# A change to a kernel

A Trainium2 kernel in raw Bass. Each change is traced through the code before it is run; then its result is given, and at the end why.

## The inputs

From the reference program:

~~~python
kernel_name = 'mk_rec_standalone_d1_rec_r8_21c91a'
~~~

The reference program's inputs, by name, type and shape:

~~~text
r_dense: float32 [512, 13]
r_sparse_idx: int32 [512, 26]
L0_rec_emb_tables: float32 [26, 12500, 64]
L0_rec_dw1: float32 [13, 64]
L0_rec_db1: float32 [64]
L0_rec_dw2: float32 [64, 64]
L0_rec_db2: float32 [64]
L0_rec_ow1: float32 [2079, 512]
L0_rec_ob1: float32 [512]
L0_rec_ow2: float32 [512, 256]
L0_rec_ob2: float32 [256]
L0_rec_ow3: float32 [256, 128]
L0_rec_ob3: float32 [128]
L0_rec_ow4: float32 [128, 1]
L0_rec_ob4: float32 [1]
~~~

## The kernel

This version passes the check below.

~~~python
from contextlib import ExitStack
import concourse.bass as bass
from concourse import mybir
B = 512
NF = 26
V = 12500
D = 64
ND = 13
NE = NF + 1
H1, H2, H3 = 512, 256, 128
P = 128
TILES = B // P
FIELD_CHUNKS = NF // 2
QUAD = 32
SLOTS = 7
QUAD_SLOTS = [6, 6, 7, 7]
PLACES = 4 * SLOTS
DENSE_PLACE = SLOTS - 1
IDLE_PLACE = 2 * SLOTS - 1
SPARSE_PLACES = [SLOTS * q + s for q in range(4) for s in range(QUAD_SLOTS[q])]
ONES_ROW = PLACES
CHUNKS = FIELD_CHUNKS + SLOTS
W_FIRST = 4
W_GROUP = 2
W_GROUPS = CHUNKS // W_GROUP
W_RING = 5
FREE_AT = {0: 4, 8: 8, 16: 12, 24: 13}
BANK_FROM = [0, 72, P]
AHEAD = 5
LAYER2_AT = {9: (0, 1), 11: (2,)}
LAG = 2
FIRST, LAST = 0, TILES - 1
DENSE_X, DENSE_W1, DENSE_W2, DENSE_B1, DENSE_B2 = 0, B, B + D, B + 2 * D, B + 2 * D + 1
DENSE_COLS = B + 2 * D + 2
IDENT, OW2, OW3 = 0, P, P + 4 * H2
OW4 = OW3 + 2 * H3
OB2, OB3, OB4 = OW4 + 1, OW4 + 3, OW4 + 4
SMALL_COLS = OW4 + 5
F32 = mybir.dt.float32
F32R = mybir.dt.float32r
I32 = mybir.dt.int32
ACT = mybir.ActivationFunctionType
ALU = mybir.AluOpType
def build(nc, idx, tables, dense_pack, small_pack, w1, out):
    with ExitStack() as ctx:
        def sb(name, shape, dt=F32):
            return ctx.enter_context(nc.sbuf_tensor(name, shape, dt))
        def ps(name, shape):
            return ctx.enter_context(nc.psum_tensor(name, shape, F32))
        def sem(name):
            return ctx.enter_context(nc.semaphore(name))
        idx_raw = sb("idx_raw", [P, TILES, NF], I32)
        idx_wrap = sb("idx_wrap", [P, TILES, NF], I32)
        idx_pos = sb("idx_pos", [P, TILES, NF], I32)
        table_base = sb("table_base", [P, TILES, NF], I32)
        rows = sb("rows", [P, TILES, NF], I32)
        tile_rows = sb("tile_rows", [P, 2, NF], I32)
        gathered = sb("gathered", [P, NF, D])
        dense_sb = sb("dense_sb", [D, DENSE_COLS])
        small = sb("small", [P, SMALL_COLS])
        dense_h = sb("dense_h", [D, B])
        dense_emb = sb("dense_emb", [D, B])
        w_raw = sb("w_raw", [P, W_RING, W_GROUP, H1])
        w_hi = sb("w_hi", [P, CHUNKS, H1], F32R)
        w_lo = sb("w_lo", [P, CHUNKS, H1], F32R)
        emb = sb("emb", [P, PLACES, P])
        x_hi = sb("x_hi", [P, FIELD_CHUNKS, P], F32R)
        x_lo = sb("x_lo", [P, FIELD_CHUNKS, P], F32R)
        pairs = sb("pairs", [P, SLOTS, P])
        p_hi = sb("p_hi", [P, SLOTS, P], F32R)
        p_lo = sb("p_lo", [P, SLOTS, P], F32R)
        z1 = sb("z1", [P, H1])
        z1t = sb("z1t", [P, H1 // P, P])
        z2t = sb("z2t", [P, H2 // P, P])
        z3t = sb("z3t", [P, P])
        y = sb("y", [1, B])
        ident = small[:, IDENT:IDENT + P]
        ow2 = small[:, OW2:OW2 + 4 * H2].rearrange("p (k n) -> p k n", k=4)
        ow3 = small[:, OW3:OW3 + 2 * H3].rearrange("p (k n) -> p k n", k=2)
        ow4 = small[:, OW4:OW4 + 1]
        turned = [ps(f"turned{i}", [P, 512]) for i in range(2)]
        acc = ps("acc", [P, H1])
        inter = [ps(f"inter{i}", [P, 512]) for i in range(2)]
        bank_a, bank_b, bank_c = (ps(f"bank_{x}", [P, 512]) for x in "abc")
        dense_mm1, dense_mm2 = bank_a[0:D, :], bank_b[0:D, :]
        z1_turned = [bank_a[:, 0:P], bank_b[:, 0:P], bank_c[:, 0:2 * P]]
        z2_ps = [bank_a[:, 0:P], bank_b[:, 0:P]]
        z3_ps = inter[0][:, 0:P]
        y_ps = inter[1][0:1, 0:P]
        idx_in = sem("idx_in")
        base_made = sem("base_made")
        idx_step = sem("idx_step")
        rows_ready = sem("rows_ready")
        rows_done = sem("rows_done")
        dense_in = sem("dense_in")
        small_in = sem("small_in")
        w_in = [sem(f"w_in{i}") for i in range(W_RING)]
        w_hi_done = sem("w_hi_done")
        w_lo_done = sem("w_lo_done")
        dense_mm = sem("dense_mm")
        dense_act = sem("dense_act")
        ones_set = sem("ones_set")
        chunk_in = [sem(f"chunk_in{c}") for c in range(FIELD_CHUNKS)]
        chunk_free = sem("chunk_free")
        hi_done = sem("hi_done")
        raw_done = sem("raw_done")
        pool_went_on = sem("pool_went_on")
        pe_went_on = sem("pe_went_on")
        lo_done = sem("lo_done")
        dense_placed = sem("dense_placed")
        inter_done = sem("inter_done")
        moved_act = sem("moved_act")
        moved_dve = sem("moved_dve")
        p_hi_done = sem("p_hi_done")
        p_lo_done = sem("p_lo_done")
        acc_done = sem("acc_done")
        z1_done = sem("z1_done")
        z1_turn = sem("z1_turn")
        z1t_done = sem("z1t_done")
        z2_mm = sem("z2_mm")
        z2_act = sem("z2_act")
        z2_dve = sem("z2_dve")
        z3_mm = sem("z3_mm")
        z3_act = sem("z3_act")
        y_mm = sem("y_mm")
        y_done = sem("y_done")
        y_out = sem("y_out")
        block = ctx.enter_context(nc.Block())
        SPLIT_SLOTS = [(0, 1), (1, 4), (4, SLOTS)]
        PARTS = len(SPLIT_SLOTS)
        Z1_STEPS = [(0, 1), (1, 2), (2, 4)]
        STEPS = len(Z1_STEPS)
        LAYER2_STEPS = [[(0, 0)], [(0, 1), (1, 0), (1, 1)], [(0, 2), (0, 3), (1, 2), (1, 3)]]
        def place(s):
            return SPARSE_PLACES[s]
        def move(copy, k, quads):
            b0, b1 = BANK_FROM[k:k + 2]
            for j in quads:
                for q in range(4):
                    top = QUAD_SLOTS[q]
                    src = inter[k][QUAD * j:QUAD * j + PLACES, 0:(b1 - b0) // 4 * PLACES] \
                        .rearrange("p (n g) -> p n g", g=PLACES)[:, :, SLOTS * q:SLOTS * q + top]
                    dst = pairs[QUAD * q:QUAD * q + PLACES, 0:top, b0:b1] \
                        .rearrange("p s (n j) -> p n s j", j=4)[:, :, :, j]
                    last = copy(dst, src)
            return last
        @block.sync
        def _(sp):
            sp.dma_start(idx_raw[:], idx).then_inc(idx_in, 16)
            for g in range(W_GROUPS):
                if g >= W_RING:
                    sp.wait_ge(w_lo_done, g - W_RING + 1)
                sp.dma_start(w_raw[:, g % W_RING], w1[:, g * W_GROUP:(g + 1) * W_GROUP, :]) \
                  .then_inc(w_in[g % W_RING], 16)
            sp.wait_ge(y_done, TILES)
            sp.dma_start(out, y[:]).then_inc(y_out, 16)
            sp.wait_ge(y_out, 16)
        @block.gpsimd
        def _(pool):
            nc.gpsimd.iota(table_base[:], pattern=[[0, TILES], [V, NF]], base=0,
                           channel_multiplier=0).then_inc(base_made, 1)
            with pool.Fori(0, TILES // 2) as pair:
                for half in range(2):
                    t = pair * 2 + half
                    pool.wait_ge(rows_ready, t + 1)
                    for s in range(NF):
                        c = s // 2
                        if s in FREE_AT:
                            pool.wait_ge(chunk_free, t * FIELD_CHUNKS + FREE_AT[s])
                            pool.sem_inc(pool_went_on, 1)
                        pool.indirect_dma_start(
                            out=gathered[:, s, :], out_offset=None, in_=tables,
                            in_offset=bass.IndirectOffsetOnAxis(ap=tile_rows[:, half, s:s + 1], axis=0),
                        ).then_inc(chunk_in[c], 16)
        @block.tensor
        def _(pe):
            pe.sem_inc(chunk_free, FIELD_CHUNKS)
            pe.wait_ge(dense_in, 16)
            nc.tensor.matmul(dense_mm1, dense_sb[0:ND, DENSE_W1:DENSE_W1 + D],
                             dense_sb[0:ND, DENSE_X:DENSE_X + B], start=True, stop=True).then_inc(dense_mm, 1)
            pe.wait_ge(dense_act, 1)
            nc.tensor.matmul(dense_mm2, dense_sb[:, DENSE_W2:DENSE_W2 + D],
                             dense_h[:], start=True, stop=True).then_inc(dense_mm, 1)
            pe.wait_ge(small_in, 16)
            def product_hi(hi, chunk, first=False):
                nc.tensor.matmul(acc[:], hi, w_hi[:, chunk, :], start=first, stop=False)
                nc.tensor.matmul(acc[:], hi, w_lo[:, chunk, :], start=False, stop=False)
            def product_lo(lo, chunk, last=False):
                return nc.tensor.matmul(acc[:], lo, w_hi[:, chunk, :], start=False, stop=last)
            def turn(t, c):
                pe.wait_ge(chunk_in[c], t * 32 + 32)
                if c >= 2:
                    pe.wait_ge(raw_done, t * NF + 2 * (c - 1))
                nc.tensor.transpose(turned[c % 2][:, 0:P], gathered[:, 2 * c:2 * c + 2, :]
                                    .rearrange("p f d -> p (f d)"), ident).then_inc(chunk_free, 1)
            def field_product(t, c):
                pe.wait_ge(lo_done, t * FIELD_CHUNKS + c + 1)
                product_hi(x_hi[:, c, :], c, first=(c == 0))
                product_lo(x_lo[:, c, :], c)
            def interactions(t):
                pe.wait_ge(raw_done, (t + 1) * NF)
                pe.wait_ge(dense_placed, t + 1)
                pe.sem_inc(pe_went_on, 1)
                for k in range(2):
                    for b in range(BANK_FROM[k], BANK_FROM[k + 1]):
                        j, n = b % 4, (b - BANK_FROM[k]) // 4
                        mm = nc.tensor.matmul(inter[k][QUAD * j:QUAD * j + PLACES, n * PLACES:(n + 1) * PLACES],
                                              emb[0:D, :, b], emb[0:D, :, b], start=True, stop=True)
                    mm.then_inc(inter_done, 1)
            def pair_product(t, part):
                pe.wait_ge(p_hi_done, t * PARTS + part + 1)
                for s in range(*SPLIT_SLOTS[part]):
                    product_hi(p_hi[:, s, :], FIELD_CHUNKS + s)
                pe.wait_ge(p_lo_done, t * PARTS + part + 1)
                for s in range(*SPLIT_SLOTS[part]):
                    mm = product_lo(p_lo[:, s, :], FIELD_CHUNKS + s, last=(s == SLOTS - 1))
                if part == PARTS - 1:
                    mm.then_inc(acc_done, 1)
            def z1_to_features(t):
                for step, (k0, k1) in enumerate(Z1_STEPS):
                    pe.wait_ge(z1_done, t * STEPS + step + 1)
                    for k in range(k0, k1):
                        mm = nc.tensor.transpose(z1_turned[step][:, (k - k0) * P:(k - k0 + 1) * P],
                                                 z1[:, k * P:(k + 1) * P], ident)
                    mm.then_inc(z1_turn, 1)
            def layer2(t, steps=range(STEPS)):
                for step in steps:
                    pe.wait_ge(z1t_done, t * STEPS + step + 1)
                    for m, k in LAYER2_STEPS[step]:
                        mm = nc.tensor.matmul(z2_ps[m], ow2[:, k, m * P:(m + 1) * P],
                                              z1t[:, k, :], start=(k == 0), stop=(k == H1 // P - 1))
                        if k == H1 // P - 1:
                            mm.then_inc(z2_mm, 1)
            def layer3(t):
                pe.wait_ge(z2_act, t + 1)
                nc.tensor.matmul(z3_ps, ow3[:, 0, :], z2t[:, 0, :], start=True, stop=False)
                pe.wait_ge(z2_dve, t + 1)
                nc.tensor.matmul(z3_ps, ow3[:, 1, :], z2t[:, 1, :], start=False, stop=True) \
                  .then_inc(z3_mm, 1)
            def layer4(t):
                pe.wait_ge(z3_act, t + 1)
                nc.tensor.matmul(y_ps, ow4, z3t[:], start=True, stop=True).then_inc(y_mm, 1)
            for c in range(AHEAD):
                turn(0, c)
            for c in range(AHEAD):
                pe.wait_ge(w_lo_done, c // W_GROUP + 1)
                field_product(0, c)
            pe.wait_ge(w_lo_done, W_GROUPS)
            def tile(t, first=False, last=False):
                for c in range(AHEAD, FIELD_CHUNKS):
                    turn(t, c)
                    if c - LAG >= AHEAD:
                        field_product(t, c - LAG)
                    if last and c in LAYER2_AT:
                        layer2(t - 1, LAYER2_AT[c])
                held = FIELD_CHUNKS - (2 if last else 1)
                for c in range(FIELD_CHUNKS - LAG, held):
                    field_product(t, c)
                interactions(t)
                for c in range(held, FIELD_CHUNKS):
                    field_product(t, c)
                if not first and not last:
                    layer2(t - 1)
                for part in range(PARTS):
                    if not last:
                        turn(t + 1, part)
                    pair_product(t, part)
                if not last:
                    turn(t + 1, PARTS)
                if not first:
                    layer3(t - 1)
                z1_to_features(t)
                if not last:
                    field_product(t + 1, 0)
                    for c in range(PARTS + 1, AHEAD):
                        turn(t + 1, c)
                    field_product(t + 1, 1)
                if not first:
                    layer4(t - 1)
                if not last:
                    for c in range(2, AHEAD):
                        field_product(t + 1, c)
            tile(FIRST, first=True)
            with pe.Fori(FIRST + 1, LAST) as t:
                tile(t)
            tile(LAST, last=True)
            layer2(LAST)
            layer3(LAST)
            layer4(LAST)
        @block.scalar
        def _(act):
            act.dma_start(dense_sb[:], dense_pack).then_inc(dense_in, 16)
            act.dma_start(small[:], small_pack).then_inc(small_in, 16)
            act.wait_ge(dense_mm, 1)
            nc.scalar.activation(dense_h[:], dense_mm1, ACT.Relu,
                                 bias=dense_sb[:, DENSE_B1:DENSE_B1 + 1]).then_inc(dense_act, 1)
            act.wait_ge(dense_mm, 2)
            nc.scalar.activation(dense_emb[:], dense_mm2, ACT.Relu,
                                 bias=dense_sb[:, DENSE_B2:DENSE_B2 + 1]).then_inc(dense_act, 1)
            def weights_hi(g):
                act.wait_ge(w_in[g % W_RING], 16 * (g // W_RING + 1))
                nc.scalar.activation(w_hi[:, g * W_GROUP:(g + 1) * W_GROUP, :], w_raw[:, g % W_RING],
                                     ACT.Copy).then_inc(w_hi_done, 1)
            for g in range(W_FIRST):
                weights_hi(g)
            act.wait_ge(small_in, 16)
            def raw(t, c):
                bank = turned[c % 2]
                act.wait_ge(chunk_free, t * FIELD_CHUNKS + FIELD_CHUNKS + c + 1)
                nc.scalar.activation(emb[:, place(2 * c), :], bank[:, 0:P], ACT.Copy).then_inc(raw_done, 1)
                nc.scalar.activation(emb[0:D, place(2 * c + 1), :], bank[D:P, 0:P], ACT.Copy) \
                  .then_inc(raw_done, 1)
            def moves(t):
                for k in range(2):
                    act.wait_ge(inter_done, t * 2 + k + 1)
                    move(lambda dst, src: nc.scalar.activation(dst, src, ACT.Copy), k, (0, 1)) \
                        .then_inc(moved_act, 1)
                act.wait_ge(moved_act, t * 2 + 2)
                act.wait_ge(moved_dve, t * 2 + 2)
            def pairs_hi(part):
                part = slice(*SPLIT_SLOTS[part])
                nc.scalar.activation(p_hi[:, part, :], pairs[:, part, :], ACT.Copy).then_inc(p_hi_done, 1)
            def z1_relu(t):
                act.wait_ge(acc_done, t + 1)
                for k0, k1 in Z1_STEPS:
                    nc.scalar.activation(z1[:, k0 * P:k1 * P], acc[:, k0 * P:k1 * P], ACT.Relu).then_inc(z1_done, 1)
            def z2_relu(t):
                act.wait_ge(z2_mm, t * 2 + 1)
                nc.scalar.activation(z2t[:, 0, :], z2_ps[0], ACT.Relu,
                                     bias=small[:, OB2:OB2 + 1]).then_inc(z2_act, 1)
            def z3_relu(t):
                act.wait_ge(z3_mm, t + 1)
                nc.scalar.activation(z3t[:], z3_ps, ACT.Relu,
                                     bias=small[:, OB3:OB3 + 1]).then_inc(z3_act, 1)
            def tile(t, first=False, last=False):
                for c in range(AHEAD, FIELD_CHUNKS):
                    raw(t, c)
                    if last and c == FIELD_CHUNKS - 1:
                        z2_relu(t - 1)
                moves(t)
                for part in range(PARTS):
                    pairs_hi(part)
                if not first and not last:
                    z2_relu(t - 1)
                if not last:
                    for c in range(PARTS):
                        raw(t + 1, c)
                z1_relu(t)
                if not first:
                    z3_relu(t - 1)
                if not last:
                    for c in range(PARTS, AHEAD):
                        raw(t + 1, c)
            for c in range(AHEAD):
                raw(0, c)
            for g in range(W_FIRST, W_GROUPS):
                weights_hi(g)
            tile(FIRST, first=True)
            with act.Fori(FIRST + 1, LAST) as t:
                tile(t)
            tile(LAST, last=True)
            z2_relu(LAST)
            z3_relu(LAST)
        @block.vector
        def _(dve):
            dve.wait_ge(idx_in, 16)
            def row_numbers(n, tiles, to, done):
                nc.vector.tensor_scalar(idx_wrap[:, tiles, :], idx_raw[:, tiles, :], 0, V, ALU.is_lt, ALU.mult) \
                  .then_inc(idx_step, 1)
                dve.wait_ge(idx_step, n + 1)
                nc.vector.scalar_tensor_tensor(idx_pos[:, tiles, :], idx_raw[:, tiles, :], -V,
                                               idx_wrap[:, tiles, :], ALU.max, ALU.add).then_inc(idx_step, 1)
                dve.wait_ge(idx_step, n + 2)
                dve.wait_ge(base_made, 1)
                nc.vector.scalar_tensor_tensor(to, idx_pos[:, tiles, :], V - 1, table_base[:, tiles, :],
                                               ALU.min, ALU.add).then_inc(done, 1)
            row_numbers(0, slice(0, 1), tile_rows[:, 0:1, :], rows_ready)
            row_numbers(2, slice(1, TILES), rows[:, 1:TILES, :], rows_done)
            nc.vector.memset(pairs[:], 1.0).then_inc(ones_set, 1)
            nc.vector.memset(emb[:, IDLE_PLACE, :], 0.0).then_inc(ones_set, 1)
            def weights_lo(g):
                dve.wait_ge(w_hi_done, g + 1)
                part = slice(g * W_GROUP, (g + 1) * W_GROUP)
                nc.vector.tensor_tensor(w_lo[:, part, :], w_raw[:, g % W_RING], w_hi[:, part, :],
                                        ALU.subtract).then_inc(w_lo_done, 1)
            for g in range(W_FIRST):
                weights_lo(g)
            dve.wait_ge(dense_act, 2)
            dve.wait_ge(ones_set, 2)
            dve.wait_ge(small_in, 16)
            def dense_place(t):
                tile = bass.ds(t * P, P)
                if t is not FIRST:
                    dve.wait_ge(p_lo_done, t * PARTS)
                nc.vector.tensor_copy(emb[0:D, DENSE_PLACE, :], dense_emb[:, tile])
                nc.vector.tensor_copy(pairs[0:D, SLOTS - 1, :], dense_emb[:, tile]).then_inc(dense_placed, 1)
            def split(t, c):
                x = emb[:, place(2 * c), :]
                dve.wait_ge(raw_done, t * NF + 2 * c + 1)
                nc.vector.tensor_copy(x_hi[:, c, :], x).then_inc(hi_done, 1)
                dve.wait_ge(hi_done, t * FIELD_CHUNKS + c + 1)
                nc.vector.tensor_tensor(x_lo[:, c, :], x, x_hi[:, c, :], ALU.subtract).then_inc(lo_done, 1)
            def moves(t):
                for k in range(2):
                    dve.wait_ge(inter_done, t * 2 + k + 1)
                    move(nc.vector.tensor_copy, k, (2, 3)).then_inc(moved_dve, 1)
            def pairs_lo(t, part):
                dve.wait_ge(p_hi_done, t * PARTS + part + 1)
                part = slice(*SPLIT_SLOTS[part])
                nc.vector.tensor_tensor(p_lo[:, part, :], pairs[:, part, :], p_hi[:, part, :],
                                        ALU.subtract).then_inc(p_lo_done, 1)
            def z1_features(t):
                for step, (k0, k1) in enumerate(Z1_STEPS):
                    dve.wait_ge(z1_turn, t * STEPS + step + 1)
                    nc.vector.tensor_copy(z1t[:, k0:k1, :], z1_turned[step].rearrange("p (k b) -> p k b", b=P)) \
                      .then_inc(z1t_done, 1)
            def z2_relu(t):
                dve.wait_ge(z2_mm, t * 2 + 2)
                nc.vector.tensor_scalar(z2t[:, 1, :], z2_ps[1], small[:, OB2 + 1:OB2 + 2], 0.0,
                                        ALU.add, ALU.max).then_inc(z2_dve, 1)
            def outputs(t):
                dve.wait_ge(y_mm, t + 1)
                nc.vector.tensor_scalar(y[:, bass.ds(t * P, P)], y_ps, small[0:1, OB4:OB4 + 1], None,
                                        ALU.add).then_inc(y_done, 1)
            def next_rows(t):
                nc.vector.tensor_copy(tile_rows[:, bass.ds((t + 1) % 2, 1), :], rows[:, bass.ds(t + 1, 1), :]) \
                  .then_inc(rows_ready, 1)
            def tile(t, first=False, last=False):
                if not last:
                    next_rows(t)
                for c in range(AHEAD, FIELD_CHUNKS):
                    split(t, c)
                    if last and c == FIELD_CHUNKS - 1:
                        z2_relu(t - 1)
                moves(t)
                for part in range(PARTS):
                    pairs_lo(t, part)
                if not first and not last:
                    z2_relu(t - 1)
                if not last:
                    dense_place(t + 1)
                    for c in range(PARTS):
                        split(t + 1, c)
                z1_features(t)
                if not last:
                    split(t + 1, PARTS)
                if not first:
                    outputs(t - 1)
                if not last:
                    for c in range(PARTS + 1, AHEAD):
                        split(t + 1, c)
            dense_place(FIRST)
            for c in range(AHEAD):
                split(0, c)
            for g in range(W_FIRST, W_GROUPS):
                weights_lo(g)
            dve.wait_ge(rows_done, 1)
            tile(FIRST, first=True)
            with dve.Fori(FIRST + 1, LAST) as t:
                tile(t)
            tile(LAST, last=True)
            z2_relu(LAST)
            outputs(LAST)
def lay_out(inputs):
    import numpy as np
    def given(name):
        return np.asarray(inputs[name])
    ow1 = given("L0_rec_ow1")
    w1 = np.zeros((P, CHUNKS, H1), ow1.dtype)
    fields = ow1[D:NE * D].reshape(FIELD_CHUNKS, P, H1)
    w1[:, 0:FIELD_CHUNKS] = fields.transpose(1, 0, 2)
    places = [DENSE_PLACE, *SPARSE_PLACES]
    for g in range(1, NE):
        q, slot = divmod(places[g], SLOTS)
        for f in range(g):
            pair = NE * D + f * NE - f * (f + 1) // 2 + g - f - 1
            w1[QUAD * q + places[f], FIELD_CHUNKS + slot] = ow1[pair]
    w1[0:D, CHUNKS - 1] = ow1[0:D]
    w1[ONES_ROW, FIELD_CHUNKS] = given("L0_rec_ob1")
    dense_pack = np.zeros((D, DENSE_COLS), ow1.dtype)
    dense_pack[0:ND, DENSE_X:DENSE_X + B] = given("r_dense").T
    dense_pack[0:ND, DENSE_W1:DENSE_W1 + D] = given("L0_rec_dw1")
    dense_pack[:, DENSE_W2:DENSE_W2 + D] = given("L0_rec_dw2")
    dense_pack[:, DENSE_B1] = given("L0_rec_db1")
    dense_pack[:, DENSE_B2] = given("L0_rec_db2")
    small = np.zeros((P, SMALL_COLS), ow1.dtype)
    small[:, IDENT:IDENT + P] = np.eye(P, dtype=ow1.dtype)
    small[:, OW2:OW2 + 4 * H2] = given("L0_rec_ow2").reshape(4, P, H2).transpose(1, 0, 2).reshape(P, -1)
    small[:, OW3:OW3 + 2 * H3] = given("L0_rec_ow3").reshape(2, P, H3).transpose(1, 0, 2).reshape(P, -1)
    small[:, OW4:OW4 + 1] = given("L0_rec_ow4")
    small[:, OB2:OB2 + 2] = given("L0_rec_ob2").reshape(2, P).T
    small[:, OB3] = given("L0_rec_ob3")
    small[0, OB4] = given("L0_rec_ob4")[0]
    idx = given("r_sparse_idx").reshape(TILES, P, NF).transpose(1, 0, 2)
    return {
        "idx": np.ascontiguousarray(idx),
        "tables": given("L0_rec_emb_tables").reshape(NF * V, D),
        "dense_pack": dense_pack,
        "small_pack": small,
        "w1": w1,
    }
def kernel(**inputs):
    import concourse.bacc as bacc
    from concourse.bass_utils import run_bass_kernel_spmd
    nc = bacc.Bacc("TRN2", target_bir_lowering=False, num_devices=1)
    arrays = lay_out(inputs)
    args = [nc.dram_tensor(name, a.shape, mybir.dt.from_np(a.dtype), kind="ExternalInput").ap()
            for name, a in arrays.items()]
    out = nc.dram_tensor("out", (1, B), F32, kind="ExternalOutput").ap()
    build(nc, *args, out)
    got = run_bass_kernel_spmd(nc, [arrays], core_ids=[0])
    return got.results[0]["out"].reshape(B, 1)
~~~

## The check

Each version is built for the chip and then run in the instruction-level simulator with its race detector on. The run must end, and the outputs must be finite and agree with the reference within bounds. A version can fail by a data race, a semaphore race, a deadlock, NaN or inf, wrong values, a read of memory that it has not written, or a refusal by the build. The simulator fills memory that was never written with NaN and refuses most reads of bytes that still belong to an earlier tile.

## Change 1, to the kernel above

~~~diff
--- before.py
+++ after.py
@@ -104,6 +104,7 @@
         chunk_free = sem("chunk_free")
         hi_done = sem("hi_done")
         raw_done = sem("raw_done")
+        last_raw = sem("last_raw")
         pool_went_on = sem("pool_went_on")
         pe_went_on = sem("pe_went_on")
         lo_done = sem("lo_done")
@@ -198,7 +199,11 @@
                 product_hi(x_hi[:, c, :], c, first=(c == 0))
                 product_lo(x_lo[:, c, :], c)
             def interactions(t):
-                pe.wait_ge(raw_done, (t + 1) * NF)
+                if t is LAST:
+                    pe.wait_ge(last_raw, 1)
+                    pe.wait_ge(raw_done, (t + 1) * NF - 1)
+                else:
+                    pe.wait_ge(raw_done, (t + 1) * NF)
                 pe.wait_ge(dense_placed, t + 1)
                 pe.sem_inc(pe_went_on, 1)
                 for k in range(2):
@@ -308,6 +313,8 @@
                 bank = turned[c % 2]
                 act.wait_ge(chunk_free, t * FIELD_CHUNKS + FIELD_CHUNKS + c + 1)
                 nc.scalar.activation(emb[:, place(2 * c), :], bank[:, 0:P], ACT.Copy).then_inc(raw_done, 1)
+                if t is LAST and c == FIELD_CHUNKS - 1:
+                    return
                 nc.scalar.activation(emb[0:D, place(2 * c + 1), :], bank[D:P, 0:P], ACT.Copy) \
                   .then_inc(raw_done, 1)
             def moves(t):
@@ -396,6 +403,9 @@
                 nc.vector.tensor_copy(pairs[0:D, SLOTS - 1, :], dense_emb[:, tile]).then_inc(dense_placed, 1)
             def split(t, c):
                 x = emb[:, place(2 * c), :]
+                if t is LAST and c == FIELD_CHUNKS - 1:
+                    dve.wait_ge(chunk_free, t * FIELD_CHUNKS + FIELD_CHUNKS + c + 1)
+                    nc.vector.tensor_copy(emb[0:D, place(2 * c + 1), :], turned[c % 2][D:P, 0:P]).then_inc(last_raw, 1)
                 dve.wait_ge(raw_done, t * NF + 2 * c + 1)
                 nc.vector.tensor_copy(x_hi[:, c, :], x).then_inc(hi_done, 1)
                 dve.wait_ge(hi_done, t * FIELD_CHUNKS + c + 1)
~~~

### Trace

1. The hunks, in order.
- Hunk 1 adds the semaphore `last_raw`.
- Hunk 2: for `t is LAST`, TensorE's `interactions` waits `last_raw >= 1` and `raw_done >= (t + 1) * NF - 1`.
- Hunk 3: ScalarE's `raw` skips its second copy for the last tile's chunk 12, along with one `raw_done` increment.
- Hunk 4: VectorE's `split` makes that copy, `turned[c % 2][D:P, 0:P]` to `emb[0:D, place(2 * c + 1), :]`, behind a `chunk_free` wait, and increments `last_raw`.

2. When do the new branches fire? `LAST = 3`, `FIELD_CHUNKS = 13`, so the case is t = 3, c = 12. Each engine calls `tile(LAST, last=True)`, which passes the object `LAST` itself, so `t is LAST` holds. In `tile(FIRST)` t is 0 and the lookahead calls have c below 5. Inside the `Fori` loops t is a loop value. The branches fire once per engine. The bank is `turned[0]` and the destination is `place(25)` = 21 + 6 = 27, inside `PLACES = 28`.

3. Do the `raw_done` counts still close? Tiles 0 to 2 give 78 increments. Tile 3 chunks 0 to 11 bring the count to 102, and the single remaining copy of chunk 12 brings it to 103.
- `interactions(3)` waits 4 * 26 - 1 = 103, which is the final value and needs every ScalarE increment.
- `split(3, 12)` waits 78 + 24 + 1 = 103.
- `turn(3, 12)` waits 78 + 22 = 100.
No wait asks for 104. `last_raw` has one increment and one wait for 1, so no other increment can meet it.

4. Is the new VectorE wait right? `pe.sem_inc(chunk_free, FIELD_CHUNKS)` starts the count at 13, and each transpose adds 1. `turn(3, 12)` is transpose number 39 + 13 = 52, giving 65. The new wait is 39 + 13 + 12 + 1 = 65, the last value the semaphore takes. The increment is attached to the transpose, so `turned[0][:, 0:P]` is complete when VectorE reads it. `turn(3, 12)` needs only `chunk_in[12]` and `raw_done >= 100`, neither of which depends on this copy. There is no cycle.

5. Can the write to `emb[0:D, 27, :]` overtake the previous tile's readers? Those are the matmuls of `interactions(2)`, issued before `turn(3, 12)`. The Trainium skill, page "PSUM — Partial Sum Buffer", states that matmuls complete in program order, so `chunk_free` at 65 covers them. VectorE has also passed `dve.wait_ge(inter_done, t * 2 + k + 1)` in `moves(2)`. The next reader, `interactions(3)`, sits behind `pe.wait_ge(last_raw, 1)`. The neighbouring VectorE instructions touch `x_lo[:, 11, :]` and `emb[:, place(24), :]`, which is place 26, so they use other bytes.

6. Are the operands legal? The copy has one fp32 PSUM input starting at partition 64 and an fp32 SBUF output starting at partition 0, 64 partitions by 128 columns. VectorE may read PSUM, and both starts lie on quadrant boundaries. The Trainium skill does not say whether a 64-partition shift from 64 to 0 is accepted for this copy, so a refusal by the build stays a small open possibility.

7. Who else is in `turned[0]` while VectorE reads it? ScalarE runs `act.wait_ge(chunk_free, ...)` with the same value, 65, and then `activation(emb[:, place(2 * c), :], bank[:, 0:P], ACT.Copy)`. That read covers partitions 0 to 127, all four quadrants of the bank. VectorE reads partitions 64 to 127, quadrants 2 and 3, of the same bank and the same columns. Does any wait separate them? The line `dve.wait_ge(raw_done, t * NF + 2 * c + 1)` comes after the new copy. Before it, VectorE's latest `raw_done` wait is 101, from `split(3, 11)`, while the ScalarE read in question signals 103. ScalarE does not wait on `last_raw`. Both engines are released by one increment and nothing orders their reads.

8. Does read against read count? The same PSUM page states that two engines on one bank and quadrant at once raise a collision error, ScalarE read with VectorE read included, and that colliding readers mostly get wrong data. The existing shared reads in `move` avoid this: ScalarE takes quadrants `(0, 1)` of `inter[k]` and VectorE takes `(2, 3)`. Here quadrants 2 and 3 are read by both engines.

9. Remaining places. No transpose writes `turned[0]` after `turn(3, 12)`, so no later write meets either reader. `z2_relu(t - 1)` on both engines follows the changed calls and keeps its `z2_mm` waits.

10. Weighing. The semaphore counts, the deadlock check and the ordering of the `emb` write all close. The possible refusal in step 6 would come first but rests on nothing stated. The missing order between the ScalarE and VectorE reads of `turned[0]`, quadrants 2 and 3, is present on every schedule, in tile 3 at chunk 12. The forecast is a PSUM bank conflict reported as a data race. A pass would need the detector to overlook two reads.

Verdict before the run: it fails with a data race (chance of passing: 13 in 100).

### Result

The version failed with a data race.

~~~text
PsumBankConflict: PSUM bank conflict (core 0): Activation READ(turned0) and the earlier DVE READ(turned0) both use PSUM bank 0, partitions 64-95, and nothing orders them: the earlier instruction is DVE instruction #202 and engine Activation is only synchronized with DVE instructions through #197.
Prior Instruction I-1872 : DVE TensorCopy wait:S[chunk_free]>=65 out=[dt.float32@emb_set+3456:[[3584, 64], [1, 128]]] in=[dt.float32@turned0_set+32768:[[512, 64], [1, 128]]]  update:S[last_raw]++1
Current Instruction I-1453 : ACT Activation wait:S[chunk_free]>=65 out=[dt.float32@emb_set+3328:[[3584, 128], [1, 128]]] in=[dt.float32@turned0_set:[[512, 128], [1, 128]], 0, 1, 0] func=ActivationFunctionType.Copy  update:S[raw_done]++1
~~~

## Trying a fix

Step 7 found this fault: ACT I-1453 and DVE I-1872 both wait only `chunk_free` >= 65 and read `turned0`, bank 0, partitions 64-95. The `raw_done` wait for 103 must stand before the new copy; no other printed place has this slip.

~~~diff
--- before.py
+++ after.py
@@ -404,8 +404,8 @@
             def split(t, c):
                 x = emb[:, place(2 * c), :]
+                dve.wait_ge(raw_done, t * NF + 2 * c + 1)
                 if t is LAST and c == FIELD_CHUNKS - 1:
                     dve.wait_ge(chunk_free, t * FIELD_CHUNKS + FIELD_CHUNKS + c + 1)
                     nc.vector.tensor_copy(emb[0:D, place(2 * c + 1), :], turned[c % 2][D:P, 0:P]).then_inc(last_raw, 1)
-                dve.wait_ge(raw_done, t * NF + 2 * c + 1)
                 nc.vector.tensor_copy(x_hi[:, c, :], x).then_inc(hi_done, 1)
                 dve.wait_ge(hi_done, t * FIELD_CHUNKS + c + 1)
~~~

The 103rd `raw_done` increment comes from ScalarE's read of `turned[0]` on all four quadrants, so VectorE's read now starts after it completes. ScalarE never waits on `last_raw`, so no cycle arises, and all counts stay as they were. The read of partitions 64 to 127 written to 0 to 63 was built before the report. A second fault hidden behind the first is the remaining risk, and a small one: the `emb` write is still covered by `chunk_free` and `last_raw`. Chance of passing: 94 in 100.

The patched version passed the check.

The run confirms that the order supplied by the `raw_done` wait for 103 clears the conflict, and the check found no second fault behind it; the patched version was not run on a chip. The patch cures the fault and keeps the copy on VectorE. It gives up the overlap of the two reads of `turned[0]`. A wait on `last_raw` before ScalarE's read would order them the other way round.

## Why change 1 failed

The deciding rule is in the Trainium skill, "PSUM — Partial Sum Buffer": two engines must not use one bank and quadrant at once, even when both only read. Before the change ScalarE alone read `turned`, and `chunk_free` and `raw_done` ordered its reads against the transposes.

By that page a run on a chip would go wrong if the reads overlap, with a collision error and mostly wrong data for the readers; this was not run.

The trace in hindsight. Step 7 decided it, with step 8 for the rule; both hold. The message confirms place 27 (offset 3456 = 27 × 128), place 26 (3328 = 26 × 128) and the start at partition 64 (32768 = 64 × 512). The doubt of step 6 is settled, since the build accepted the copy from partition 64 to partition 0, and so is the closing doubt of step 10, since the detector does report two unordered reads. The patched version passed with the semaphore counts unchanged, which bears out steps 3 and 4.

To carry over. When a PSUM read moves to a second engine, list the quadrants of that bank that each engine touches, and check that a semaphore orders the two wherever they overlap. A shared wait on the producer does not order two readers against each other.
